# A change to a kernel

A Trainium2 kernel in raw Bass. Each change is traced through the code before it is run; then its result is given, and at the end why.

## The inputs

From the reference program:

~~~python
kernel_name = 'mk_vit_tower_cls_d1_tok_img1024_r4_9b7a0b'
~~~

The reference program's inputs, by name, type and shape:

~~~text
x: float32 [32, 3, 96, 96]
cls_tok: float32 [1, 1, 256]
L0_tok_W: float32 [768, 256]
L0_tok_b: float32 [256]
L0_tok_cls_token: float32 [1, 1, 256]
L0_tok_pos_embedding: float32 [1, 37, 256]
L0_tok_gamma: float32 [256]
L0_tok_beta: float32 [256]
L0_attn_W_in: float32 [256, 256]
L0_attn_W_k: float32 [256, 256]
L0_attn_W_v: float32 [256, 256]
L0_attn_W_q: float32 [256, 256]
L0_attn_W_beta: float32 [256, 256]
L0_attn_b_beta: float32 [8, 32]
L0_attn_W_out: float32 [256, 256]
L0_ffn_wq: float32 [256, 256]
L0_ffn_wk: float32 [256, 256]
L0_ffn_wv: float32 [256, 256]
L0_ffn_wo: float32 [256, 256]
L0_ffn_w_router: float32 [256, 8]
L0_ffn_wg: float32 [8, 256, 704]
L0_ffn_wu: float32 [8, 256, 704]
L0_ffn_wd: float32 [8, 704, 256]
L0_ffn_g1: float32 [256]
L0_ffn_g2: float32 [256]
~~~

## The kernel

This version passes the check below. Parts that the changes do not touch are left out, as marked.

~~~python
from contextlib import ExitStack
import concourse.bass as bass
from concourse import mybir
from concourse.alu_op_type import AluOpType as ALU
ACT = mybir.ActivationFunctionType
AX = mybir.AxisListType
F32 = mybir.dt.float32
BF16 = mybir.dt.bfloat16
ds = bass.ds
P = 128
IMAGES = 32
PATCHES = 36
T = PATCHES + 2
E = 256
EC = E // P
DPATCH = 768
DC = DPATCH // P
PAIRS = IMAGES // 2
SLOT = 64
TOKENS = IMAGES * T
NH_CELL, NCELL = 8, 32
B4 = P // NCELL
B8 = IMAGES // B4
CHUNK = B8 * T
HEADS, DH = 16, 16
HG = HEADS // EC
EXPERTS = 8
HID = 704
TOPK = 2
TILES = (TOKENS * TOPK + EXPERTS * (P - 1)) // P
PARTS = 3
EPS_LN = 1e-5
EPS_RMS = 1e-6
class Mem:
# ... lines 35 to 37 left out
    def __enter__(self):
        self.stack.__enter__()
        return self
    def __exit__(self, *a):
        return self.stack.__exit__(*a)
    def sb(self, name, shape, dt=F32):
        return self.stack.enter_context(self.nc.sbuf_tensor(name, shape, dt))
    def sem(self, name):
# ... lines 46 to 52 stand in the diff
        w = m.sb("tok_w", [P, DC, E])
        xt = m.sb("tok_x", [P, GROUP, DC, P])
        pos, bias = m.sb("tok_pos", [P, E]), m.sb("tok_bias", [P, E])
        gamma, beta = m.sb("tok_gamma", [P, E]), m.sb("tok_beta", [P, E])
        add = m.sb("tok_add", [P, E])
        n1, n2 = m.sb("tok_normed", [P, GROUP, E]), m.sb("tok_scaled", [P, GROUP, E])
        stats, stats2 = m.sb("tok_stats", [P, GROUP, 6]), m.sb("tok_stats2", [P, GROUP, 6])
        mv = m.sb("tok_mv", [P, 2, GROUP, 2])
        ve, sd, rs = m.sb("tok_ve", [P, 2, GROUP]), m.sb("tok_sd", [P, 2, GROUP]), m.sb("tok_rs", [P, 2, GROUP])
        z = m.sb("tok_z", [P, GROUP, E])
        w_in, tab_in = m.sem("w_in"), m.sem("tab_in")
        x_in = [m.sem(f"x_in{s}") for s in range(GROUP)]
        add_ready, proj_done, h_ready, stats_ready, mv_ready = (m.sem(n) for n in (
            "add_ready", "proj_done", "h_ready", "stats_ready", "mv_ready"))
        ve_ready, sd_ready, rs_ready = m.sem("ve_ready"), m.sem("sd_ready"), m.sem("rs_ready")
        n_ready, g_ready, h0_ready = m.sem("n_ready"), m.sem("g_ready"), m.sem("h0_ready")
        stats2_ready, mv2_ready = m.sem("stats2_ready"), m.sem("mv2_ready")
        z_ready, zt_done, zt_out = m.sem("z_ready"), m.sem("zt_done"), m.sem("zt_out")
        block = m.stack.enter_context(nc.Block())
        @block.sync
        def _(sp):
            sp.dma_start(w[:], d["tok_W"]).then_inc(w_in, 16)
            for s in range(GROUP):
                sp.dma_start(xt[:, s], d["xT"][s]).then_inc(x_in[s], 16)
# ... lines 77 to 82 stand in the diff
                    sp.dma_start(xt[:, s], d["xT"][ds(GROUP * g + s, 1)].rearrange("a p c n -> (a p) c n")
                                 ).then_inc(x_in[s], 16)
        @block.tensor
        def _(pe):
            def project(g, first):
                for s in range(GROUP):
                    pe.wait_ge(x_in[s], 16 * g + 16)
                    if not first:
# ... lines 91 to 94 left out
            def turn(g, first):
                for s in range(GROUP):
                    pe.wait_ge(z_ready, GROUP * g + s + 1)
                    if not first:
                        pe.wait_ge(zt_out, GROUP * g + (s + 1 - GROUP))
                    for c in range(EC):
                        mm = pe.transpose(ps[:, GROUP + s, c * P:(c + 1) * P], z[:, s, c * P:(c + 1) * P], ident[:])
                    mm.then_inc(zt_done, 1)
# ... lines 103 to 106 left out
            turn(0, True)
            with pe.Fori(2, GROUPS) as g:
                project(g, False)
                turn(g - 1, False)
            turn(GROUPS - 1, False)
        @block.vector
        def _(dve):
            dve.wait_ge(tab_in, 80)
            dve.tensor_tensor(add[:], pos[:], bias[:], ALU.add).then_inc(add_ready, 1)
            dve.wait_ge(add_ready, 1)
            def alone(sem, value):
                dve.wait_ge(add_ready, 1)
                dve.wait_ge(sem, value)
            def inverse_deviation(k, g, source, st_ready, ready):
                alone(st_ready, GROUP * g + GROUP)
                for s in range(GROUP):
                    dve.bn_aggr(mv[:, k, s], source[:, s]).then_inc(ready, 1)
                dve.wait_ge(ready, GROUP * g + GROUP)
                dve.tensor_scalar(ve[:, k], mv[:, k, :, 1], EPS_LN, None, ALU.add).then_inc(ve_ready, 1)
                dve.wait_ge(sd_ready, 2 * g + k + 1)
                dve.reciprocal(rs[:, k], sd[:, k]).then_inc(rs_ready, 1)
                dve.wait_ge(rs_ready, 2 * g + k + 1)
            def group(g, first):
                for s in range(GROUP):
                    dve.wait_ge(proj_done, GROUP * g + s + 1)
                    dve.tensor_tensor(row(h_all, GROUP * g + s), ps[:, s, 0:E], add[:], ALU.add).then_inc(h_ready, 1)
                alone(h_ready, GROUP * g + GROUP)
                for s in range(GROUP):
                    dve.bn_stats(stats[:, s], row(h_all, GROUP * g + s)).then_inc(stats_ready, 1)
                inverse_deviation(0, g, stats, stats_ready, mv_ready)
                for s in range(GROUP):
                    dve.tensor_scalar(n1[:, s], row(h_all, GROUP * g + s), mv[:, 0, s, 0:1], rs[:, 0, s:s + 1],
                                      ALU.subtract, ALU.mult).then_inc(n_ready, 1)
                for s in range(GROUP):
                    dve.wait_ge(n_ready, GROUP * g + s + 1)
                    dve.tensor_tensor(n2[:, s], n1[:, s], gamma[:], ALU.mult).then_inc(g_ready, 1)
                for s in range(GROUP):
                    dve.wait_ge(g_ready, GROUP * g + s + 1)
                    dve.tensor_tensor(row(h_all, GROUP * g + s), n2[:, s], beta[:], ALU.add).then_inc(h0_ready, 1)
                alone(h0_ready, GROUP * g + GROUP)
                for s in range(GROUP):
                    dve.bn_stats(stats2[:, s], row(h_all, GROUP * g + s)).then_inc(stats2_ready, 1)
                inverse_deviation(1, g, stats2, stats2_ready, mv2_ready)
                for s in range(GROUP):
                    if not first:
                        dve.wait_ge(zt_done, GROUP * g + (s + 1 - GROUP))
                    dve.tensor_scalar(z[:, s], row(h_all, GROUP * g + s), mv[:, 1, s, 0:1], rs[:, 1, s:s + 1],
                                      ALU.subtract, ALU.mult).then_inc(z_ready, 1)
# ... lines 155 to 158 left out
        def _(act):
            def deviations(g):
                for k in range(2):
                    act.wait_ge(ve_ready, 2 * g + k + 1)
                    act.activation(sd[:, k], ve[:, k], ACT.Sqrt).then_inc(sd_ready, 1)
            def copy_out(g):
                for s in range(GROUP):
                    act.wait_ge(zt_done, GROUP * g + s + 1)
                    src = ps[:, GROUP + s, 0:E].rearrange("q (c i t) -> q c i t", c=EC, i=2)
                    for c in range(EC):
                        cp = act.activation(pair_columns(zT, GROUP * g + s)[:, c], src[:, c, :, 0:T], ACT.Copy)
                    cp.then_inc(zt_out, 1)
            deviations(0)
            with act.Fori(1, GROUPS) as g:
# ... lines 173 to 228 stand in the diff
            def product(w, src, bank, n, c):
                for k in range(EC):
# ... lines 231 to 330 stand in the diff
    LAST = T - 1
    with Mem(nc, "scan") as m:
        S = [m.sb(f"state{a}", [P, N]) for a in range(2)]
        Pb = [m.sb(f"s_times_kn{a}", [P, N]) for a in range(2)]
        Qb = [m.sb(f"s_times_q{a}", [P, N]) for a in range(2)]
        Tb = [m.sb(f"beta_s{a}", [P, N]) for a in range(2)]
        bsb = [m.sb(f"beta_sb{a}", [P, N]) for a in range(2)]
# ... lines 338 to 342 left out
        p_ready, r_done, u_ready, a_ready, s_ready, q_ready, o_done, t_ready = (
            [m.sem(f"{n}{a}") for a in range(2)] for n in (
                "p_ready", "r_done", "u_ready", "a_ready", "s_ready", "q_ready", "o_done", "t_ready"))
        beta_done, beta_ready, v1_done, o_out = (m.sem(n) for n in ("beta_done", "beta_ready", "v1_done", "o_out"))
        row_in, stored = ([m.sem(f"{n}{s}") for s in range(2)] for n in ("row_in", "stored"))
        zeroed, row_zeroed, const_in = m.sem("zeroed"), m.sem("row_zeroed"), m.sem("const_in")
        block = m.stack.enter_context(nc.Block())
# ... lines 350 to 365 left out
        def _(sp):
            for t, src in ((sel, "part_rows_to_block"), (neg, "minus_block_ones"), (osel, "block_sum_to_row")):
                sp.dma_start(t[:], d[src]).then_inc(const_in, 16)
            rows = v_rows.rearrange("(g b t) (a n) -> a g b t n", g=B4, t=T, a=PARTS)
            def load(t, s):
                for a in range(PARTS):
                    sp.dma_start(vrow[B4 * a:B4 * a + B4, s].rearrange("q b k m -> q b (k m)"),
                                 rows[a][:, :, ds(t, 1), :].rearrange("g b t n -> g b (t n)")).then_inc(row_in[s], 16)
            def store(t, s):
                for k in range(4):
                    sp.dma_start(o_rows.rearrange("(g k b) t n -> k g b t n", g=B4, k=4)[k][:, :, ds(t, 1), :]
                                 .rearrange("g b t n -> g b (t n)"), obuf[4 * k:4 * k + 4, s]).then_inc(stored[s], 16)
# ... lines 378 to 380 left out
            def cycle(c, s, i=None):
                if i is not None or c >= 2:
                    sp.wait_ge(o_out, c - 1)
                    store(c - 2, s)
# ... lines 385 to 391 left out
        def _(pool):
            def cycle(c, s, i=None):
                for a in range(2):
                    pool.wait_ge(beta_ready, 2 * c + 1 + a)
                    if i is None and c == 0:
                        pool.wait_ge(zeroed, 2)
                    else:
                        pool.wait_ge(s_ready[a], c)
                    pool.tensor_tensor(Tb[a][:], bsb[a][:], S[a][:], ALU.mult).then_inc(t_ready[a], 1)
            cycles(pool, cycle, last=LAST)
        @block.scalar
        def _(act):
            def beta_copy(a, c, first):
# ... lines 405 to 407 left out
                act.activation(bsb[a][:], ps[:, 4:6, :].rearrange("q n x -> q (n x)"), ACT.Copy).then_inc(beta_ready, 1)
            def tanh(a, n):
                act.wait_ge(a_ready[a], n)
                act.activation(S[a][:], Tb[a][:], ACT.Tanh).then_inc(s_ready[a], 1)
# ... lines 412 to 429 left out
        def _(dve):
# ... lines 431 to 436 left out
            def s_kn(a, c, first):
                if not first:
                    dve.wait_ge(s_ready[a], c)
                dve.tensor_tensor(st(Pb[a][:]), st(S[a][:]), vec(kn, c, a), ALU.mult).then_inc(p_ready[a], 1)
            def s_q(a, t, first):
# ... lines 442 to 444 left out
                dve.tensor_tensor(st(Qb[a][:]), st(S[a][:]), vec(qn, t, a), ALU.mult).then_inc(q_ready[a], 1)
            def update(a, t):
                dve.wait_ge(r_done[a], t + 1)
                dve.tensor_tensor(D(a), D(a), vec(kn, t, a), ALU.mult).then_inc(u_ready[a], 1)
                dve.wait_ge(u_ready[a], t + 1)
                dve.wait_ge(t_ready[a], t + 1)
                dve.tensor_tensor(Tb[a][:], ps[:, 2 * a:2 * a + 2, :].rearrange("q n x -> q (n x)"), Tb[a][:],
                                  ALU.add).then_inc(a_ready[a], 1)
# ... lines 453 to 466 left out
        def _(pe):
            pe.wait_ge(const_in, 48)
            def rows(kind, a, s, bank, more):
# ... lines 470 to 484 left out
            def cycle(c, s, i=None):
                front, back = i is not None or c <= LAST, i is not None or c >= 1
                if front:
# ... lines 488 to 490 left out
                    rows(1, 1, s, 4, False).then_inc(beta_done, 1)
# ... lines 492 to 496 left out
                if front:
                    if back:
                        pe.wait_ge(a_ready[1], c)
                    rows(0, 1, s, 2, True).then_inc(v1_done, 1)
                if i is not None or c < LAST:
# ... lines 502 to 506 left out
                    rows(1, 0, 1 - s, 4, False).then_inc(beta_done, 1)
# ... lines 508 to 514 left out
            rows(1, 0, 0, 4, False).then_inc(beta_done, 1)
# ... lines 516 to 519 left out
def ring(eng, step, count=PAIRS):
# ... lines 521 to 525 left out
def cell_output_stage(nc, d, ps, o_pad, h_all, xh_all, xnT, ident, wd, w_late, x_slots):
    GROUP = 4
    GROUPS = PAIRS // GROUP
    CT, Y, XT = 0, 2, 6
    with Mem(nc, "cell_output") as m:
# ... lines 531 to 541 left out
        (w_in, zeroed, zero_ready, emptied, th_ready, a_ready, c_ready, ct_done, ct_out, y_done, h_ready, st_ready,
         mv_ready, ve_ready, sd_ready, rs_ready, xh_ready, vr_ready, ms_ready, rm_ready, rr_ready, xn_ready, xt_done,
         xt_out) = (
            m.sem(n) for n in (
# ... lines 546 to 548 left out
        o_in = [m.sem("o_in_first"), m.sem("o_in_rest")]
        block = m.stack.enter_context(nc.Block())
# ... lines 551 to 553 left out
        def _(sp):
# ... lines 555 to 565 left out
            sp.dma_start(x_slots.rearrange("(n q) e -> q n e", q=P),
                         zero[:].rearrange("q (a e) -> q a e", a=1).broadcast_to([P, TILES, E])).then_inc(emptied, 16)
            sp.wait_ge(emptied, 16)
        @block.scalar
        def _(act):
            def tanh(g, first):
                act.wait_ge(o_in[0 if first else 1], 32 if first else 32 * (GROUPS - 1))
                for s in range(GROUP):
                    if not first:
                        act.wait_ge(a_ready, GROUP * g + (s + 1 - GROUP))
                    act.activation(th[:, s], row(o, GROUP * g + s), ACT.Tanh, scale=0.5).then_inc(th_ready, 1)
            def copy_cell(g, first):
                for s in range(GROUP):
# ... lines 579 to 581 left out
                    act.activation(cellT[:, s], bank(CT, s), ACT.Copy).then_inc(ct_out, 1)
            def copy_xn(g):
                for s in range(GROUP):
                    act.wait_ge(xt_done, GROUP * g + s + 1)
                    src = bank(XT, s).rearrange("q (c i t) -> q c i t", c=EC, i=2)
                    for c in range(EC):
                        cp = act.activation(pair_columns(xnT, GROUP * g + s)[:, c], src[:, c, :, 0:T], ACT.Copy,
                                            scale=g1[:, c:c + 1])
                    cp.then_inc(xt_out, 1)
            def roots(g):
                act.wait_ge(ve_ready, g + 1)
                act.activation(sd[:], ve[:], ACT.Sqrt).then_inc(sd_ready, 1)
                act.wait_ge(ms_ready, g + 1)
                act.activation(rm[:], ms[:], ACT.Sqrt).then_inc(rm_ready, 1)
# ... lines 596 to 610 left out
        def _(pe):
            def turn(g, first):
                for s in range(GROUP):
                    pe.wait_ge(c_ready, GROUP * g + s + 1)
                    if not first or s >= 2:
                        pe.wait_ge(ct_out, GROUP * g + s - 1)
                    for c in range(EC):
                        mm = pe.transpose(bank(CT, s)[:, c * P:(c + 1) * P], cell[:, s, c * P:(c + 1) * P], ident[:])
                    mm.then_inc(ct_done, 1)
            def product(g, first):
                for s in range(GROUP):
                    pe.wait_ge(ct_out, GROUP * g + s + 1)
                    if not first:
                        pe.wait_ge(h_ready, GROUP * g + (s + 1 - GROUP))
                    for c in range(EC):
                        mm = pe.matmul(ps[:, Y + s, 0:E], cellT[:, s, c * P:(c + 1) * P], wo[:, c, :],
                                       start=(c == 0), stop=(c == EC - 1))
                    mm.then_inc(y_done, 1)
# ... lines 629 to 648 left out
        def _(dve):
# ... lines 650 to 708 left out
def rotary_stage(nc, d, ps, xnT, qr, kr):
    NW = CHUNK
    cells = [(n, c) for n in range(TOKENS // NW) for c in range(EC)]
    with Mem(nc, "rotary") as m:
# ... lines 713 to 715 left out
        w_in, mm_done, t1_ready, t2_ready, r_ready = (m.sem(n) for n in (
            "w_in", "mm_done", "t1_ready", "t2_ready", "r_ready"))
        block = m.stack.enter_context(nc.Block())
        @block.sync
        def _(sp):
            for k, src in enumerate(("wq", "wk", "wq_perm", "wk_perm")):
                sp.dma_start(w[:, k], d[src]).then_inc(w_in, 16)
            sp.dma_start(cos[:], d["cos"]).then_inc(w_in, 16)
            sp.dma_start(sin[:], d["sin"]).then_inc(w_in, 16)
        @block.tensor
        def _(pe):
            pe.wait_ge(w_in, 96)
            for j, (n, c) in enumerate(cells):
                if j >= 2:
                    pe.wait_ge(t2_ready, 2 * j - 2)
                for k in range(4):
                    for e in range(EC):
                        mm = pe.matmul(ps[:, 4 * (j % 2) + k, 0:NW], w[:, k, e, c * P:(c + 1) * P],
                                       xnT[:, e, n * NW:(n + 1) * NW], start=(e == 0), stop=(e == EC - 1))
                mm.then_inc(mm_done, 1)
        @block.vector
        def _(dve):
            dve.wait_ge(w_in, 96)
            def tab(t):
                return t[:].rearrange("q (a t) -> q a t", a=1).broadcast_to([P, NW // T, T])
            for j, (n, c) in enumerate(cells):
                dve.wait_ge(mm_done, j + 1)
                if j >= 2:
                    dve.wait_ge(r_ready, 2 * j - 2)
                for k in range(2):
                    for t, table, bank, ready in ((t1, cos, k, t1_ready), (t2, sin, 2 + k, t2_ready)):
                        dve.tensor_tensor(t[:, j % 2, k].rearrange("q (a t) -> q a t", t=T),
                                          ps[:, 4 * (j % 2) + bank, 0:NW].rearrange("q (a t) -> q a t", t=T),
                                          tab(table), ALU.mult).then_inc(ready, 1)
        @block.gpsimd
        def _(pool):
            for j, (n, c) in enumerate(cells):
                for k, dst in enumerate((qr, kr)):
                    pool.wait_ge(t1_ready, 2 * j + k + 1)
                    pool.wait_ge(t2_ready, 2 * j + k + 1)
                    pool.tensor_tensor(dst[:, c, n * NW:(n + 1) * NW], t1[:, j % 2, k], t2[:, j % 2, k], ALU.add
                                       ).then_inc(r_ready, 1)
            pool.wait_ge(r_ready, 2 * len(cells))
def attention_stage(nc, d, ps, xnT, qr, kr, h_all, xh_all, ss, ident):
    W = HG * T
    with Mem(nc, "attention") as m:
# ... lines 762 to 782 left out
        block = m.stack.enter_context(nc.Block())
        PT, SC, VB, PV, AT, WO = 0, 2, 4, 5, 6, 7
# ... lines 785 to 795 left out
        def _(sp):
            for t, src in ((wv, "wv"), (wo, "wo"), (causal, "causal"), (hmask, "head_mask")):
                sp.dma_start(t[:], d[src]).then_inc(c_in, 16)
        @block.gpsimd
        def _(pool):
# ... lines 801 to 822 left out
        def _(pe):
# ... lines 824 to 878 left out
        def _(act):
            def cycle(c, s, loop):
# ... lines 881 to 889 left out
                if has(c, loop, 0):
# ... lines 891 to 895 left out
                    for k in range(2):
                        rows = slice(SLOT * k, SLOT * k + SLOT)
                        src = ps[rows, VB, :].rearrange("q (i h a e) -> q i h a e", i=2, a=2, e=DH)
# ... lines 899 to 914 left out
        def _(dve):
# ... lines 916 to 920 left out
            def cycle(c, s, loop):
# ... lines 922 to 928 left out
                if has(c, loop, 0):
# ... lines 930 to 933 left out
                    for e in range(EC):
                        add = dve.tensor_tensor(sc[:, s, HG * e:HG * e + HG],
# ... lines 936 to 957 left out
def router_stage(nc, d, ps, h_all, xh_all, ss, wg, wu, w_in, slot_hi, slot_lo, w_hi, w_lo, tile_expert, x_slots, ident):
    with Mem(nc, "router") as m:
# ... lines 960 to 970 left out
        before, allones = m.sb("rows_before", [P, P]), m.sb("all_ones", [P, P])
# ... lines 972 to 983 left out
        block = m.stack.enter_context(nc.Block())
        @block.sync
        def _(sp):
            for t, src in ((wr, "w_router"), (g2, "g2_rows"), (before, "rows_before"), (allones, "all_ones"),
                           (valid, "valid_rows"), (off, "off_slots"), (starts, "tile_starts"), (index, "tile_index")):
                sp.dma_start(t[:], d[src]).then_inc(c_in, 16)
            for e in range(EXPERTS):
                for t, src in ((wg, "wg"), (wu, "wu")):
                    sp.dma_start(t[:, e], d[src][e]).then_inc(w_in, 16)
        @block.gpsimd
        def _(pool):
            pool.wait_ge(slots_ready, 2)
            for p in range(PAIRS):
                for slot in (slot_hi, slot_lo):
                    pool.indirect_dma_start(x_slots, bass.IndirectOffsetOnAxis(ap=slot[:, p:p + 1], axis=0),
                                            xh_all[:, p, :], None, bounds_check=TILES * P - 1, oob_is_err=False
                                            ).then_inc(scattered, 16)
            pool.wait_ge(scattered, 16 * 2 * PAIRS)
        @block.tensor
        def _(pe):
            pe.wait_ge(c_in, 128)
            def turn(p, s, first):
                pe.wait_ge(xf_ready, p + 1)
                if not first:
                    pe.wait_ge(xt_out, p - 1)
                for c in range(EC):
                    mm = pe.transpose(ps[:, s, c * P:(c + 1) * P], xf[:, s, c * P:(c + 1) * P], ident[:])
                mm.then_inc(xt_done, 1)
                pe.wait_ge(xt_out, p + 1)
                if not first:
                    pe.wait_ge(l_ready, p - 1)
                for c in range(EC):
                    mm = pe.matmul(ps[:, 2 + s, 0:EXPERTS], xp[:, s, c, :], wr[:, c, :], start=(c == 0), stop=(c == EC - 1))
                mm.then_inc(l_done, 1)
            ring(pe, turn)
            pe.wait_ge(chosen_ready, 1)
            moving = chosen[:].rearrange("q p e -> q (p e)")
            pe.matmul(ps[:, 4, 0:P], before[:], moving, start=True, stop=True).then_inc(rank_done, 1)
            pe.matmul(ps[:, 5, 0:P], allones[:], moving, start=True, stop=True).then_inc(rank_done, 1)
        @block.scalar
        def _(act):
            act.wait_ge(ms_ready, 1)
            act.activation(rm[:], ms[:], ACT.Sqrt).then_inc(rm_ready, 1)
            def out(p, s, first):
                act.wait_ge(xt_done, p + 1)
                if not first:
                    act.wait_ge(l_done, p - 1)
                act.activation(xp[:, s].rearrange("q c n -> q (c n)"), ps[:, s, 0:E], ACT.Copy).then_inc(xt_out, 1)
            ring(act, out)
            act.wait_ge(chain, 2)
            act.activation(pb[:], lg[:], ACT.Exp).then_inc(e_ready, 1)
        @block.vector
        def _(dve):
# ... lines 1037 to 1047 left out
            def scaled(p, s, first):
                if not first:
                    dve.wait_ge(xt_done, p - 1)
                dve.scalar_tensor_tensor(out=xf[:, s], in0=row(xh_all, p), scalar=rr[:, ds(p, 1)], in1=g2[:],
                                         op0=ALU.mult, op1=ALU.mult).then_inc(xf_ready, 1)
            def logits(p, s):
                dve.tensor_scalar(row(xh_all, p), xf[:, s], 1.0, None, ALU.mult).then_inc(xs_ready, 1)
                dve.wait_ge(l_done, p + 1)
                dve.tensor_scalar(row(lg, p), ps[:, 2 + s, 0:EXPERTS], 1.0, None, ALU.mult).then_inc(l_ready, 1)
# ... lines 1057 to 1076 left out
            dve.wait_ge(e_ready, 1)
# ... lines 1078 to 1133 left out
def experts_stage(nc, d, ps, wg, wu, wd, w_in, tile_expert, x_slots, y_slots, ident):
# ... lines 1135 to 1137 left out
    G, U, HT, XT, Y = 0, 2, 4, 6, 7
    with Mem(nc, "experts") as m:
# ... lines 1140 to 1144 left out
        (xt_done, xt_out, gu_done, g_ready, h_ready, ht_done, ht_out, y_done, y_ready) = (m.sem(n) for n in (
            "xt_done", "xt_out", "gu_done", "g_ready", "h_ready", "ht_done", "ht_out", "y_done", "y_ready"))
        x_in, y_out = ([m.sem(f"{n}{s}") for s in range(2)] for n in ("x_in", "y_out"))
        block = m.stack.enter_context(nc.Block())
# ... lines 1149 to 1159 left out
        def _(sp):
            for s in range(2):
                sp.dma_start(x[:, s], tile(x_slots, s)).then_inc(x_in[s], 16)
            def cycle(c, s, loop):
                if loop or c + 2 < TILES:
                    sp.wait_ge(xt_done, c + 1)
                    sp.dma_start(x[:, s], tile(x_slots, c + 2)).then_inc(x_in[s], 16)
                if loop or c >= 1:
                    sp.wait_ge(y_ready, c)
                    sp.dma_start(tile(y_slots, c - 1), y[:, 1 - s]).then_inc(y_out[1 - s], 16)
            cycles(sp, cycle)
            for s in range(2):
                sp.wait_ge(y_out[s], 16 * (TILES // 2))
        @block.tensor
        def _(pe):
# ... lines 1175 to 1226 left out
        def _(act):
            def x_copy(t, s, first):
# ... lines 1229 to 1231 left out
                act.activation(xT[:, s], ps[:, XT, 0:E], ACT.Copy).then_inc(xt_out, 1)
            def cycle(c, s, loop):
                if loop or 1 <= c:
# ... lines 1235 to 1239 left out
                    act.activation(hT[0:TAIL, 1 - s, FULL], ps[0:TAIL, HT + FULL // 4, (FULL % 4) * P:(FULL % 4 + 1) * P],
                                   ACT.Copy).then_inc(ht_out, 1)
# ... lines 1242 to 1248 left out
                if loop or c + 1 < TILES:
# ... lines 1250 to 1253 left out
        def _(dve):
            def cycle(c, s, loop):
                if loop or c < TILES:
                    for k in range(2):
# ... lines 1258 to 1260 left out
                        dve.tensor_tensor(h[:, s, k * HALF:(k + 1) * HALF], ps[:, U + k, 0:HALF],
                                          g[:, s, k * HALF:(k + 1) * HALF], ALU.mult).then_inc(h_ready, 1)
# ... lines 1263 to 1278 left out
            with dve.Fori(2, TILES // 2 - 1) as i:
# ... lines 1280 to 1282 left out
            for c in range(TILES - 2, TILES + 1):
                cycle(c, c % 2, False)
def combine_stage(nc, h_all, slot_hi, slot_lo, w_hi, w_lo, y_slots, out):
    RING = 4
    GROUP = 4
    with Mem(nc, "combine") as m:
        y = m.sb("y_rows", [P, 2, RING, E])
        zeroed, added = m.sem("zeroed"), [m.sem("added_hi"), m.sem("added_lo")]
        y_in = [m.sem(f"y_in{s}") for s in range(RING)]
        stored = m.sem("out_stored")
        block = m.stack.enter_context(nc.Block())
        @block.gpsimd
        def _(pool):
            pool.wait_ge(zeroed, 1)
            for p in range(PAIRS):
                if p >= RING:
                    pool.wait_ge(added[1], p - RING + 1)
                for k, slot in enumerate((slot_hi, slot_lo)):
                    pool.indirect_dma_start(y[:, k, p % RING], None, y_slots,
                                            bass.IndirectOffsetOnAxis(ap=slot[:, p:p + 1], axis=0),
                                            bounds_check=TILES * P - 1, oob_is_err=False).then_inc(y_in[p % RING], 16)
        @block.vector
        def _(dve):
            dve.memset(y[:].rearrange("q k s e -> q (k s e)"), 0.0).then_inc(zeroed, 1)
            for p in range(PAIRS):
                dve.wait_ge(y_in[p % RING], 32 * (p // RING) + 32)
                for k, w in enumerate((w_hi, w_lo)):
                    if k:
                        dve.wait_ge(added[0], p + 1)
                    dve.scalar_tensor_tensor(out=h_all[:, p], in0=y[:, k, p % RING], scalar=w[:, p:p + 1],
                                             in1=h_all[:, p], op0=ALU.mult, op1=ALU.add).then_inc(added[k], 1)
        @block.sync
        def _(sp):
            rows = out.rearrange("(p i t) e -> i t p e", i=2, t=T)
            for p in range(0, PAIRS, GROUP):
                sp.wait_ge(added[1], p + GROUP)
                for k in range(2):
                    sp.dma_start(rows[k][:, p:p + GROUP], h_all[SLOT * k:SLOT * k + T, p:p + GROUP]
                                 ).then_inc(stored, 16)
            sp.wait_ge(stored, 16 * 2 * PAIRS // GROUP)
def build(nc, d, out):
    v_rows = nc.dram_tensor("v_rows", (TOKENS, PARTS * 2 * E), BF16).ap()
    o_rows = nc.dram_tensor("o_rows", (IMAGES, T, E), F32).ap()
    x_slots = nc.dram_tensor("x_slots", (TILES * P, E), F32).ap()
    y_slots = nc.dram_tensor("y_slots", (TILES * P, E), F32).ap()
    with nc.psum_tensor("ps", [P, 8, 512], F32) as ps, Mem(nc) as m:
        ident = m.sb("ident", [P, P])
        h_all = m.sb("h_all", [P, PAIRS, E])
        w_in = m.sem("expert_w_in")
        with nc.cleanup_on_exit(), Mem(nc) as cell:
            kn = cell.sb("kn", [P, NH_CELL, CHUNK])
# ... lines 1334 to 1341 stand in the diff
        wd = m.sb("expert_wd", [P, EXPERTS, HID // P + 1, E])
        with Mem(nc) as att:
            xnT, qr, kr = (att.sb(n, [P, EC, TOKENS]) for n in ("xnT", "q_rot", "k_rot"))
            cell_output_stage(nc, d, ps, o_rows, h_all, xh_all, xnT, ident, wd, w_in, x_slots)
            rotary_stage(nc, d, ps, xnT, qr, kr)
            attention_stage(nc, d, ps, xnT, qr, kr, h_all, xh_all, ss, ident)
        wg, wu = (m.sb(n, [P, EXPERTS, EC, HID]) for n in ("expert_wg", "expert_wu"))
        slot_hi, slot_lo = (m.sb(n, [P, PAIRS], mybir.dt.int32) for n in ("slot_hi", "slot_lo"))
        w_hi, w_lo = m.sb("w_hi", [P, PAIRS]), m.sb("w_lo", [P, PAIRS])
        tile_expert = m.sb("tile_expert", [P, TILES], mybir.dt.int32)
        router_stage(nc, d, ps, h_all, xh_all, ss, wg, wu, w_in, slot_hi, slot_lo, w_hi, w_lo, tile_expert, x_slots,
                     ident)
        experts_stage(nc, d, ps, wg, wu, wd, w_in, tile_expert, x_slots, y_slots, ident)
        combine_stage(nc, h_all, slot_hi, slot_lo, w_hi, w_lo, y_slots, out)
def host_layout(np, bf16, inp):
# ... lines 1357 to 1366 left out
    def padded(rows):
        t = np.zeros((2, SLOT, E), np.float32)
        t[:, :T] = rows
# ... lines 1370 to 1377 left out
    a["W_in"], a["W_k"], a["W_q"] = (chunked(f[f"L0_attn_{n}"].T) for n in ("W_in", "W_k", "W_q"))
    a["W_vb"] = chunked(np.concatenate([f["L0_attn_W_v"].T, f["L0_attn_W_beta"].T], 1))
    a["W_out"] = chunked(f["L0_attn_W_out"].T)
    a["b_beta"] = np.ascontiguousarray(np.broadcast_to(f["L0_attn_b_beta"].reshape(1, E), (P, E)))
    perm = np.arange(E).reshape(HEADS, 2, DH // 2)[:, ::-1].reshape(E)
    for n in ("wq", "wk"):
# ... lines 1384 to 1393 left out
    a["ident"] = np.eye(P, dtype=np.float32)
    block = p // NCELL
    a["block_ones"] = (block[:, None] == block[None]).astype(np.float32)
    a["minus_block_ones"] = -a["block_ones"]
    osel = np.zeros((P, 4, P), np.float32)
    for k in range(4):
        osel[p, k, B4 * k + block] = 1.0
    a["block_sum_to_row"] = osel
    rows = (p[:, None] < PARTS * B4) & (p[:, None] % B4 == block[None])
    a["part_rows_to_block"] = rows.astype(bf16)
# ... lines 1404 to 1412 left out
    a["off_slots"] = np.where(valid, 0.0, TILES * P + 1.0 + p).astype(np.float32)[:, None]
    a["rows_before"] = (p[:, None] < p[None]).astype(np.float32)
    a["all_ones"] = np.ones((P, P), np.float32)
    a["tile_starts"] = np.ascontiguousarray(np.broadcast_to(P * np.arange(TOKENS // P + 1, dtype=np.float32),
                                                            (P, TOKENS // P + 1)))
    a["tile_index"] = np.ascontiguousarray(np.broadcast_to(np.arange(TILES, dtype=np.float32), (P, TILES)))
    a["head_mask"] = (p[:, None] // DH == np.arange(HG)[None]).astype(np.float32)
    return a
def kernel(**inputs):
# ... lines 1422 to 1427 left out
    d = {k: nc.dram_tensor(f"in_{k}", v.shape, mybir.dt.from_np(v.dtype), kind="ExternalInput").ap()
# ... lines 1429 to 1433 left out
~~~

## The check

Each version is built for the chip and then run in the instruction-level simulator with its race detector on. The run must end, and the outputs must be finite and agree with the reference within bounds. A version can fail by a data race, a semaphore race, a deadlock, NaN or inf, wrong values, a read of memory that it has not written, or a refusal by the build. The simulator fills memory that was never written with NaN and refuses most reads of bytes that still belong to an earlier tile.

## Change 1, to the kernel above

~~~diff
--- before.py
+++ after.py
@@ -46,7 +46,7 @@
         return self.nc.alloc_semaphore(f"{self.stage}_{name}")
 def pair_columns(ap, p, n=1):
     return ap[:, :, ds(p * 2 * T, 2 * T * n)].rearrange("q c (i t) -> q c i t", t=T)
-def tokens_stage(nc, d, ps, h_all, zT, ident):
+def tokens_stage(nc, d, ps, h_all, zT, ident, next_weights, next_in):
     GROUP = 4
     GROUPS = PAIRS // GROUP
     with Mem(nc, "tokens") as m:
@@ -77,6 +77,8 @@
             for t, src in ((pos, "t_pos"), (bias, "t_bias"), (gamma, "t_gamma"), (beta, "t_beta")):
                 sp.dma_start(t[:], d[src]).then_inc(tab_in, 16)
             sp.dma_start(ident[:], d["ident"]).then_inc(tab_in, 16)
+            for t, src in next_weights:
+                sp.dma_start(t[:], d[src]).then_inc(next_in, 16)
             with sp.Fori(1, GROUPS) as g:
                 for s in range(GROUP):
                     sp.wait_ge(proj_done, GROUP * g + (s + 1 - GROUP))
@@ -173,56 +175,57 @@
                 deviations(g)
                 copy_out(g - 1)
             copy_out(GROUPS - 1)
-def projections_stage(nc, d, ps, zT, kn, qn, v_rows):
+def projections_stage(nc, d, ps, zT, wt, wts_in, kn, qn, v_rows):
     TILES = -(-TOKENS // P)
     NV = 2 * E
+    RING = 4
+    PLAN = [(kind, int(i)) for kind, i in (u.split() for u in (
+        "v 0,v 1,v 2,k 0,v 3,v 4,v 5,k 1,v 6,v 7,k 2,v 8,v 9,k 3".split(",")))]
+    wi, wk, wq, wvb, bb, ones = wt
     with Mem(nc, "projections") as m:
-        wi, wk, wq = (m.sb(n, [P, EC, E]) for n in ("w_in_t", "w_k_t", "w_q_t"))
-        wvb = m.sb("w_vb_t", [P, EC, NV])
-        bb = m.sb("b_beta_rows", [P, E])
-        ones = m.sb("block_ones", [P, P])
         half = m.sb("tanh_half", [P, 2, CHUNK])
-        xpT = m.sb("xpT", [P, EC, TOKENS])
+        xpT = m.sb("xp2T", [P, EC, TOKENS])
         kT, qT = m.sb("kT", [P, EC, TOKENS]), m.sb("qT", [P, EC, TOKENS])
         sq = m.sb("k_squares", [P, 2, CHUNK])
         nrm = m.sb("k_norm", [P, EC, TOKENS])
-        vb = m.sb("vb", [P, 2, NV])
-        rest = m.sb("vb_rest", [P, 2, NV])
-        parts = m.sb("vb_parts", [P, 2, PARTS, NV], BF16)
-        (wts_in, mm_done, th_ready, xp2_ready, xp_ready, k_done, q_done, sq_ready, n2_done, n_ready, e_ready, r_ready,
+        vb = m.sb("vb", [P, RING, NV])
+        rest = m.sb("vb_rest", [P, RING, NV])
+        parts = m.sb("vb_parts", [P, RING, PARTS, NV], BF16)
+        (mm_done, th_ready, xp_ready, k_done, q_done, sq_ready, n2_done, n_ready, e_ready, r_ready,
          k_ready, kc_ready, qc_ready, turned, vb_done, bx_ready, bt_ready, b_ready, v_ready, p0_ready, r1_ready,
          p1_ready, p2_ready) = (m.sem(n) for n in (
-            "wts_in", "mm_done", "th_ready", "xp2_ready", "xp_ready", "k_done", "q_done", "sq_ready", "n2_done",
+            "mm_done", "th_ready", "xp_ready", "k_done", "q_done", "sq_ready", "n2_done",
             "n_ready", "e_ready", "r_ready", "k_ready", "kc_ready", "qc_ready", "turned", "vb_done", "bx_ready",
             "bt_ready", "b_ready", "v_ready", "p0_ready", "r1_ready", "p1_ready", "p2_ready"))
-        rows_out = [m.sem("rows_out0"), m.sem("rows_out1")]
+        rows_out = [m.sem(f"rows_out{s}") for s in range(RING)]
         block = m.stack.enter_context(nc.Block())
         cells = [(n, c) for n in range(B4) for c in range(EC)]
         def cols(n):
             return slice(n * CHUNK, (n + 1) * CHUNK)
+        def size(i):
+            return min(P, TOKENS - i * P)
         @block.sync
         def _(sp):
-            for t, src in ((wi, "W_in"), (wk, "W_k"), (wq, "W_q"), (wvb, "W_vb"), (bb, "b_beta"), (ones, "block_ones")):
-                sp.dma_start(t[:], d[src]).then_inc(wts_in, 16)
-            for h4 in range(B4):
-                for b4 in range(B4):
-                    if h4 == 0 and b4 == 0:
-                        sp.wait_ge(qc_ready, len(cells))
-                    sp.dma_start(qn[32 * b4:32 * b4 + 32, h4::B4, :], qT[32 * h4:32 * h4 + 32, :, cols(b4)]
+            def turn(dst, src, n, ready, count):
+                sp.wait_ge(ready, count)
+                for h4 in range(B4):
+                    sp.dma_start(dst[32 * n:32 * n + 32, h4::B4, :], src[32 * h4:32 * h4 + 32, :, cols(n)]
                                  ).then_inc(turned, 16)
-            sp.wait_ge(k_ready, 1)
-            for h4 in range(B4):
-                for b4 in range(B4):
-                    sp.dma_start(kn[32 * b4:32 * b4 + 32, h4::B4, :], kT[32 * h4:32 * h4 + 32, :, cols(b4)]
-                                 ).then_inc(turned, 16)
-            for i in range(TILES):
-                rows = min(P, TOKENS - i * P)
+            def store(i):
                 sp.wait_ge(p2_ready, i + 1)
-                sp.dma_start(v_rows[i * P:i * P + rows, :], parts[0:rows, i % 2].rearrange("p a n -> p (a n)")
-                             ).then_inc(rows_out[i % 2], 16)
+                sp.dma_start(v_rows[i * P:i * P + size(i), :], parts[0:size(i), i % RING].rearrange("p a n -> p (a n)")
+                             ).then_inc(rows_out[i % RING], 16)
+            for kind, i in PLAN:
+                if kind == "k":
+                    turn(qn, qT, i, qc_ready, EC * (i + 1))
+                    turn(kn, kT, i, k_ready, i + 1)
+                elif i >= 3:
+                    store(i - 3)
+            for i in range(TILES - 3, TILES):
+                store(i)
             sp.wait_ge(turned, 16 * 2 * B4 * B4)
-            sp.wait_ge(rows_out[0], 16 * ((TILES + 1) // 2))
-            sp.wait_ge(rows_out[1], 16 * (TILES // 2))
+            for s in range(RING):
+                sp.wait_ge(rows_out[s], 16 * len(range(s, TILES, RING)))
         @block.tensor
         def _(pe):
             pe.wait_ge(wts_in, 96)
@@ -231,100 +234,148 @@
                     mm = pe.matmul(ps[:, bank, 0:CHUNK], w[:, k, c * P:(c + 1) * P], src[:, k, cols(n)],
                                    start=(k == 0), stop=(k == EC - 1))
                 return mm
-            for j, (n, c) in enumerate(cells):
-                if j >= 2:
-                    pe.wait_ge(xp2_ready, j - 1)
-                product(wi, zT, j % 2, n, c).then_inc(mm_done, 1)
-            for j, (n, c) in enumerate(cells):
-                pe.wait_ge(xp_ready, 1)
-                if j >= 2:
-                    pe.wait_ge(qc_ready, j - 1)
-                product(wq, xpT, 2 + j % 2, n, c).then_inc(q_done, 1)
-            for j, (n, c) in enumerate(cells):
-                if j >= 2:
-                    pe.wait_ge(kc_ready, j - 1)
-                product(wk, xpT, 4 + j % 2, n, c).then_inc(k_done, 1)
-                pe.wait_ge(sq_ready, j + 1)
-                if j >= 2:
-                    pe.wait_ge(n_ready, j - 1)
-                pe.matmul(ps[:, 6 + j % 2, 0:CHUNK], ones[:], sq[:, j % 2, :], start=True, stop=True
-                          ).then_inc(n2_done, 1)
-            for i in range(TILES):
-                rows = min(P, TOKENS - i * P)
+            def values(i):
                 if i < 2:
-                    pe.wait_ge(xp2_ready, len(cells))
+                    pe.wait_ge(xp_ready, len(cells) - 1 + i)
                 else:
                     pe.wait_ge(bx_ready, i - 1)
                     pe.wait_ge(v_ready, i - 1)
                 for k in range(EC):
-                    mm = pe.matmul(ps[0:rows, i % 2, :], xpT[:, k, i * P:i * P + rows], wvb[:, k, :],
+                    mm = pe.matmul(ps[0:size(i), i % 2, :], xpT[:, k, i * P:i * P + size(i)], wvb[:, k, :],
                                    start=(k == 0), stop=(k == EC - 1))
                 mm.then_inc(vb_done, 1)
+            def keys_queries(n):
+                for c in range(EC):
+                    j = EC * n + c
+                    if j >= 2:
+                        pe.wait_ge(qc_ready, j - 1)
+                    product(wq, xpT, 2 + j % 2, n, c).then_inc(q_done, 1)
+                for c in range(EC):
+                    j = EC * n + c
+                    if j >= 2:
+                        pe.wait_ge(kc_ready, j - 1)
+                    product(wk, xpT, 4 + j % 2, n, c).then_inc(k_done, 1)
+                for c in range(EC):
+                    j = EC * n + c
+                    pe.wait_ge(sq_ready, j + 1)
+                    if j >= 2:
+                        pe.wait_ge(n_ready, j - 1)
+                    pe.matmul(ps[:, 6 + j % 2, 0:CHUNK], ones[:], sq[:, j % 2, :], start=True, stop=True
+                              ).then_inc(n2_done, 1)
+            for j, (n, c) in enumerate(cells):
+                if j >= 2:
+                    pe.wait_ge(xp_ready, j - 1)
+                product(wi, zT, j % 2, n, c).then_inc(mm_done, 1)
+            pe.wait_ge(xp_ready, len(cells))
+            for kind, i in PLAN:
+                (values if kind == "v" else keys_queries)(i)
         @block.scalar
         def _(act):
-            def root(j):
-                n, c = cells[j]
-                act.wait_ge(n2_done, j + 1)
-                act.activation(nrm[:, c, cols(n)], ps[:, 6 + j % 2, 0:CHUNK], ACT.Sqrt).then_inc(n_ready, 1)
+            def squash(i):
+                s, rows = i % RING, size(i)
+                act.wait_ge(vb_done, i + 1)
+                if i >= RING:
+                    act.wait_ge(r1_ready, i - RING + 1)
+                    act.wait_ge(p0_ready, i - RING + 1)
+                act.activation(vb[0:rows, s, 0:E], ps[0:rows, i % 2, 0:E], ACT.Copy, scale=0.5).then_inc(v_ready, 1)
+                act.wait_ge(bx_ready, i + 1)
+                act.activation(vb[0:rows, s, E:], vb[0:rows, s, E:], ACT.Tanh, scale=0.5).then_inc(bt_ready, 1)
+            def part0(i):
+                s, rows = i % RING, size(i)
+                act.wait_ge(b_ready, i + 1)
+                act.wait_ge(v_ready, i + 1)
+                if i >= RING:
+                    act.wait_ge(rows_out[s], 16 * (i // RING))
+                act.activation(parts[0:rows, s, 0], vb[0:rows, s], ACT.Copy).then_inc(p0_ready, 1)
+            def part1(i):
+                s, rows = i % RING, size(i)
+                act.wait_ge(r1_ready, i + 1)
+                act.activation(parts[0:rows, s, 1], rest[0:rows, s], ACT.Copy).then_inc(p1_ready, 1)
+            def keys_queries(n):
+                for c in range(EC):
+                    j = EC * n + c
+                    act.wait_ge(q_done, j + 1)
+                    act.activation(qT[:, c, cols(n)], ps[:, 2 + j % 2, 0:CHUNK], ACT.Copy, scale=0.5).then_inc(qc_ready, 1)
+                for c in range(EC):
+                    j = EC * n + c
+                    act.wait_ge(k_done, j + 1)
+                    if j >= 2:
+                        act.wait_ge(n2_done, j - 1)
+                    act.activation(sq[:, j % 2], ps[:, 4 + j % 2, 0:CHUNK], ACT.Square, scale=0.5).then_inc(sq_ready, 1)
+                    act.activation(kT[:, c, cols(n)], ps[:, 4 + j % 2, 0:CHUNK], ACT.Copy, scale=0.5).then_inc(kc_ready, 1)
+                for c in range(EC):
+                    j = EC * n + c
+                    act.wait_ge(n2_done, j + 1)
+                    act.activation(nrm[:, c, cols(n)], ps[:, 6 + j % 2, 0:CHUNK], ACT.Sqrt).then_inc(n_ready, 1)
             for j, (n, c) in enumerate(cells):
                 act.wait_ge(mm_done, j + 1)
                 if j >= 2:
-                    act.wait_ge(xp2_ready, j - 1)
+                    act.wait_ge(xp_ready, j - 1)
                 act.activation(half[:, j % 2], ps[:, j % 2, 0:CHUNK], ACT.Tanh, scale=0.5).then_inc(th_ready, 1)
-            for j, (n, c) in enumerate(cells):
-                act.wait_ge(q_done, j + 1)
-                act.activation(qT[:, c, cols(n)], ps[:, 2 + j % 2, 0:CHUNK], ACT.Copy).then_inc(qc_ready, 1)
-            for j, (n, c) in enumerate(cells):
-                act.wait_ge(k_done, j + 1)
-                if j >= 2:
-                    act.wait_ge(n2_done, j - 1)
-                act.activation(sq[:, j % 2], ps[:, 4 + j % 2, 0:CHUNK], ACT.Square).then_inc(sq_ready, 1)
-                act.activation(kT[:, c, cols(n)], ps[:, 4 + j % 2, 0:CHUNK], ACT.Copy).then_inc(kc_ready, 1)
-                if j >= 1:
-                    root(j - 1)
-            root(len(cells) - 1)
-            for i in range(TILES):
-                rows = min(P, TOKENS - i * P)
-                s = i % 2
-                act.wait_ge(bx_ready, i + 1)
-                act.activation(vb[0:rows, s, E:], vb[0:rows, s, E:], ACT.Tanh, scale=0.5).then_inc(bt_ready, 1)
-                act.wait_ge(b_ready, i + 1)
-                act.wait_ge(v_ready, i + 1)
+            for kind, i in PLAN:
+                if kind == "k":
+                    keys_queries(i)
+                    continue
+                squash(i)
+                if i >= 1:
+                    part0(i - 1)
                 if i >= 2:
-                    act.wait_ge(rows_out[s], 16 * (i // 2))
-                act.activation(parts[0:rows, s, 0], vb[0:rows, s], ACT.Copy).then_inc(p0_ready, 1)
-                act.wait_ge(r1_ready, i + 1)
-                act.activation(parts[0:rows, s, 1], rest[0:rows, s], ACT.Copy).then_inc(p1_ready, 1)
+                    part1(i - 2)
+            part0(TILES - 1)
+            part1(TILES - 2)
+            part1(TILES - 1)
         @block.vector
         def _(dve):
+            def biased(i):
+                s, rows = i % RING, size(i)
+                dve.wait_ge(vb_done, i + 1)
+                if i >= RING:
+                    dve.wait_ge(r1_ready, i - RING + 1)
+                    dve.wait_ge(p0_ready, i - RING + 1)
+                dve.scalar_tensor_tensor(out=vb[0:rows, s, E:], in0=ps[0:rows, i % 2, E:], scalar=0.5, in1=bb[0:rows],
+                                         op0=ALU.mult, op1=ALU.add).then_inc(bx_ready, 1)
+            def sigmoid(i):
+                s, rows = i % RING, size(i)
+                dve.wait_ge(bt_ready, i + 1)
+                dve.tensor_scalar(vb[0:rows, s, E:], vb[0:rows, s, E:], 0.5, 0.5, ALU.mult, ALU.add).then_inc(b_ready, 1)
+            def rest0(i):
+                s, rows = i % RING, size(i)
+                dve.wait_ge(p0_ready, i + 1)
+                if i >= RING:
+                    dve.wait_ge(p2_ready, i - RING + 1)
+                dve.tensor_tensor(rest[0:rows, s], vb[0:rows, s], parts[0:rows, s, 0], ALU.subtract).then_inc(r1_ready, 1)
+            def normalised(n):
+                dve.wait_ge(n_ready, EC * (n + 1))
+                dve.tensor_scalar(nrm[:, :, cols(n)], nrm[:, :, cols(n)], 1e-6, None, ALU.add).then_inc(e_ready, 1)
+                dve.wait_ge(e_ready, n + 1)
+                dve.reciprocal(nrm[:, :, cols(n)], nrm[:, :, cols(n)]).then_inc(r_ready, 1)
+                dve.wait_ge(r_ready, n + 1)
+                dve.wait_ge(kc_ready, EC * (n + 1))
+                dve.tensor_tensor(kT[:, :, cols(n)], kT[:, :, cols(n)], nrm[:, :, cols(n)], ALU.mult
+                                  ).then_inc(k_ready, 1)
             for j, (n, c) in enumerate(cells):
                 dve.wait_ge(th_ready, j + 1)
                 dve.scalar_tensor_tensor(out=xpT[:, c, cols(n)], in0=half[:, j % 2], scalar=1.0,
-                                         in1=ps[:, j % 2, 0:CHUNK], op0=ALU.add, op1=ALU.mult).then_inc(xp2_ready, 1)
-            dve.wait_ge(xp2_ready, len(cells))
-            dve.tensor_scalar(xpT[:], xpT[:], 0.5, None, ALU.mult).then_inc(xp_ready, 1)
-            dve.wait_ge(n_ready, len(cells))
-            dve.tensor_scalar(nrm[:], nrm[:], 1e-6, None, ALU.add).then_inc(e_ready, 1)
-            dve.wait_ge(e_ready, 1)
-            dve.reciprocal(nrm[:], nrm[:]).then_inc(r_ready, 1)
-            dve.wait_ge(r_ready, 1)
-            dve.wait_ge(kc_ready, len(cells))
-            dve.tensor_tensor(kT[:], kT[:], nrm[:], ALU.mult).then_inc(k_ready, 1)
+                                         in1=ps[:, j % 2, 0:CHUNK], op0=ALU.add, op1=ALU.mult).then_inc(xp_ready, 1)
+            for kind, i in PLAN:
+                if kind == "k":
+                    normalised(i)
+                    continue
+                biased(i)
+                if i >= 1:
+                    sigmoid(i - 1)
+                if i >= 2:
+                    rest0(i - 2)
+            sigmoid(TILES - 1)
+            rest0(TILES - 2)
+            rest0(TILES - 1)
+        @block.gpsimd
+        def _(pool):
             for i in range(TILES):
-                rows = min(P, TOKENS - i * P)
-                s = i % 2
-                dve.wait_ge(vb_done, i + 1)
-                if i >= 2:
-                    dve.wait_ge(p0_ready, i - 1)
-                dve.tensor_tensor(vb[0:rows, s, E:], ps[0:rows, s, E:], bb[0:rows], ALU.add).then_inc(bx_ready, 1)
-                dve.tensor_copy(vb[0:rows, s, 0:E], ps[0:rows, s, 0:E]).then_inc(v_ready, 1)
-                dve.wait_ge(bt_ready, i + 1)
-                dve.tensor_scalar(vb[0:rows, s, E:], vb[0:rows, s, E:], 0.5, 0.5, ALU.mult, ALU.add).then_inc(b_ready, 1)
-                dve.wait_ge(p0_ready, i + 1)
-                dve.tensor_tensor(rest[0:rows, s], vb[0:rows, s], parts[0:rows, s, 0], ALU.subtract).then_inc(r1_ready, 1)
-                dve.wait_ge(p1_ready, i + 1)
-                dve.tensor_tensor(parts[0:rows, s, 2], rest[0:rows, s], parts[0:rows, s, 1], ALU.subtract
-                                  ).then_inc(p2_ready, 1)
+                s, rows = i % RING, size(i)
+                pool.wait_ge(p1_ready, i + 1)
+                pool.tensor_tensor(parts[0:rows, s, 2], rest[0:rows, s], parts[0:rows, s, 1], ALU.subtract
+                                   ).then_inc(p2_ready, 1)
 def scan_stage(nc, d, ps, kn, qn, v_rows, o_rows):
     HALF = B8 // 2
     N = HALF * E
@@ -1334,8 +1385,12 @@
             qn = cell.sb("qn", [P, NH_CELL, CHUNK])
             with Mem(nc) as early:
                 zT = early.sb("zT", [P, EC, TOKENS])
-                tokens_stage(nc, d, ps, h_all, zT, ident)
-                projections_stage(nc, d, ps, zT, kn, qn, v_rows)
+                wi, wk, wq = (early.sb(n, [P, EC, E]) for n in ("w_in_t", "w_k_t", "w_q_t"))
+                wvb, bb, ones = early.sb("w_vb_t", [P, EC, 2 * E]), early.sb("b_beta_rows", [P, E]), early.sb("block_ones", [P, P])
+                wts_in = early.sem("projection_weights_in")
+                tokens_stage(nc, d, ps, h_all, zT, ident, (
+                    (wi, "W_in"), (wk, "W_k"), (wq, "W_q"), (wvb, "W_vb"), (bb, "b_beta"), (ones, "block_ones")), wts_in)
+                projections_stage(nc, d, ps, zT, (wi, wk, wq, wvb, bb, ones), wts_in, kn, qn, v_rows)
             scan_stage(nc, d, ps, kn, qn, v_rows, o_rows)
         xh_all = m.sb("xh_all", [P, PAIRS, E])
         ss = m.sb("hh_ss", [P, PAIRS])
~~~

### Trace

1. The hunks, in order.
   - `tokens_stage` gains `next_weights, next_in`. Its SP queue issues six more loads, with `then_inc(next_in, 16)`.
   - `projections_stage` takes the weight tiles and `wts_in` from outside. `RING = 4` and `PLAN` are new. `vb`, `rest` and `parts` go from 2 to 4 slots, and `rows_out` from 2 to 4 semaphores.
   - `xp2_ready` and the 0.5 pass over `xpT` go; 0.5 moves into the readers.
   - SP turns q and k per chunk and stores three tiles late.
   - PE, ACT and DVE follow `PLAN`. ACT copies v out of PSUM. Pool makes part 2.
   - `build` allocates the weights and `wts_in` in `early`.

2. Constants: TOKENS = 32*38 = 1216, CHUNK = 304, B4 = 4, 8 cells, TILES = 10. `size(9)` is 64. `PLAN` holds v 0..9 and k 0..3, each once.

3. Are the early loads safe across the stage boundary? The tiles live in `early`, which covers both stages, so nothing reuses their bytes. Six loads give 96, and PE still has `pe.wait_ge(wts_in, 96)`. DVE reads `bb` without its own wait, but `biased` waits on `vb_done`, incremented by PE after that wait. The 80 on `tab_in` is untouched. Space grows by 28-14 = 14 KiB in projections and 11.5 KiB in tokens. The projections tiles come to about 127 KiB, far below the roughly 208 KiB usable. Closed.

4. Are the values unchanged? `xpT` now holds (tanh+1)*ps, twice the old value. q and k copies use `scale=0.5`; Square with `scale=0.5` gives (0.5x)^2; v uses `scale=0.5`; beta is 0.5*ps + bb. Every reader is halved, and a factor of two is exact. `nrm` is used as before.

5. Cells phase. For j=2, PE waits `xp_ready` 1, so DVE has read bank 0. ACT rewriting `half[0]` waits 1 as well. DVE reads bank j%2 only after `th_ready`, hence after ACT. The last trip, j=7, waits 6. Then PE waits `xp_ready` 8 before any read of `xpT`. Ordered.

6. Keys and queries, chunk 0. PE writes banks 2, 3, 4, 5, then 6, 7 after `sq_ready` 1 and 2. ACT runs in the same order. At chunk 1, j=2: bank 2 waits `qc_ready` 1, bank 4 waits `kc_ready` 1, bank 6 waits `n_ready` 1, and `sq[0]` waits `n2_done` 1. `normalised(0)` waits `n_ready` 2 and `kc_ready` 2, touches only `cols(0)`, and increments `k_ready` to 1. `normalised(3)` waits 8 and 8. Its three steps on `nrm` are separated by `e_ready` and `r_ready`. Closed.

7. SP turns. `turn(qn, qT, 0, qc_ready, 2)` and `turn(kn, kT, 0, k_ready, 1)`: source and destination are both [32, 2, 304]. Total 4*2*4 = 32 DMAs, 512, against `16 * 2 * B4 * B4` = 512. Stores: 0..6 inside the plan, then 7, 8, 9. `rows_out` ends at 48, 48, 32, 32, matching `len(range(s, TILES, RING))`.

8. Can ring slots be overwritten early? Tile 4 reuses slot 0.
   - `biased(4)` and `squash(4)` wait `r1_ready` 1 and `p0_ready` 1, the two readers of `vb` slot 0.
   - `part0(4)` waits `rows_out[0]` 16. Store 0 follows `p2_ready` 1, hence `p1_ready` and `r1_ready`.
   - `rest0(4)` waits `p2_ready` 1, covering Pool's read of `rest` and, through `p1_ready`, ACT's.
   - `part1(4)` follows `part0(4)` on ACT, after the same store wait.

   A second store on one `rows_out` semaphore cannot begin before the first is seen: store 4 needs `part0(4)`, which needed 16. Tiles 8 and 9 wait 32. No mixed count.

9. In-place updates of `vb[..., E:]`: `bx_ready`, then Tanh, `bt_ready`, then sigmoid, `b_ready`, then `part0`. `part0` also waits ACT's own `v_ready`. `rest0` waits `p0_ready`, which implies both. Pool waits `p1_ready`, which implies `r1_ready`. All Pool operands are SBUF, and each core reads its own partitions. Tile 9 uses rows 0..63 throughout.

10. Is there a cycle? ACT at v1 needs `bx_ready` 2, first in DVE's v1, then `b_ready` 1 from `sigmoid(0)` in the same DVE step. ACT at v2 needs `r1_ready` 1 from DVE's v2 `rest0(0)`, which needs `p0_ready` 1 from ACT's v1. At k 0 ACT waits only on PE; DVE waits on ACT. SP holds at k 0 for `k_ready` 1 before store 0, while `part0(4)` needs store 0 only at v 5. At the tail, `sigmoid(9)` precedes `part0(9)`, and `rest0(8)` precedes `part1(8)`. PE at `values(2)` needs `bx_ready` 1 and `v_ready` 1, both from v0. No cycle.

11. The v/beta bank. ACT reads `ps[0:rows, i % 2, 0:E]` and DVE reads `ps[0:rows, i % 2, E:]`, each after `vb_done` i+1. At i=0 both may read bank 0, partitions 0..127, together. The old code did both reads on DVE. The Trainium skill's PSUM page says ScalarE-read with VectorE-read on one bank and quadrant raises `PSUM_COLLISION` on silicon, even at disjoint columns. This is therefore a real hardware hazard that nothing orders. For the check, the two reads write nothing, touch disjoint bytes, and cannot alter a value under ordinary race rules. Whether the detector counts a read beside a read as a bank conflict is not settled by the code. Write conflicts on these banks are closed: `values(i)` waits both `bx_ready` and `v_ready` at i-1.

12. Operands: Copy and Square with an immediate scale are ScalarE forms. `scalar_tensor_tensor` has one PSUM tensor input and one SBUF input. Stage end: SP's `rows_out` and `turned` waits imply the finish of every producer of `parts`, `kT` and `qT`.

13. Weighing. Values, slots, counts and progress all close. The one open risk is step 11, a read-read bank overlap, unsafe on hardware and a failure by data race if the detector covers it. A detector that needs a write in the pair lets it through. The riskiest new ring access, `part0(4)` into a slot still being stored, is closed by `act.wait_ge(rows_out[s], 16 * (i // RING))`. The forecast is a pass, with the bank overlap as the main doubt.

Verdict before the run: it passes the check (chance of passing: 60 in 100).

### Result

The version failed with a data race.

~~~text
PsumBankConflict: PSUM bank conflict (core 0): Activation READ(ps) and the earlier DVE READ(ps) both use PSUM bank 0, partitions 0-31, and nothing orders them: the earlier instruction is DVE instruction #170 and engine Activation is only synchronized with DVE instructions through #169.
Prior Instruction I-1025 : DVE TensorScalarPtr wait:S[projections_vb_done]>=1 out=[dt.float32@vb_set+256:[[2048, 128], [1, 256]]] in=[dt.float32@ps_set+256:[[4096, 128], [1, 256]], 0.5, dt.float32@b_beta_rows_set:[[256, 128], [1, 256]]] op0=AluOpType.mult reverse0=False op1=AluOpType.add reverse1=False apply_transpose=False is_tensor_scalar_addr=False is_scalar_tensor_tensor=True is_tensor_tensor_scan=False negate_second_output=False  update:S[projections_bx_ready]++1
Current Instruction I-837 : ACT Activation wait:S[projections_vb_done]>=1 out=[dt.float32@vb_set:[[2048, 128], [1, 256]]] in=[dt.float32@ps_set:[[4096, 128], [1, 256]], 0, 0.5, 0] func=ActivationFunctionType.Copy  update:S[projections_v_ready]++1
~~~

## Trying a fix

Step 11 found this fault. "Activation READ(ps)" is the Copy in `squash(0)`; "DVE instruction #170" is the read in `biased(0)`. Both wait only `vb_done` 1, on bank 0, partitions 0-31. Moving the Copy's following `bx_ready` wait ahead of it orders them.

~~~diff
--- before.py
+++ after.py
@@ -278,6 +278,6 @@
                     act.wait_ge(r1_ready, i - RING + 1)
                     act.wait_ge(p0_ready, i - RING + 1)
+                act.wait_ge(bx_ready, i + 1)
                 act.activation(vb[0:rows, s, 0:E], ps[0:rows, i % 2, 0:E], ACT.Copy, scale=0.5).then_inc(v_ready, 1)
-                act.wait_ge(bx_ready, i + 1)
                 act.activation(vb[0:rows, s, E:], vb[0:rows, s, E:], ACT.Tanh, scale=0.5).then_inc(bt_ready, 1)
             def part0(i):
~~~

ACT now reads bank `i % 2` only after `biased(i)`. The next DVE read of that bank follows `values(i + 2)`, which waits for `v_ready` i+1. `biased(i)` never needs the Copy of the same tile, so no cycle arises. No count or space changes. The cells phase already orders its shared reads by `th_ready`. A second fault hidden behind this early stop remains the main risk. Chance of passing: 88 in 100.

The patched version passed the check.

The run confirms that the moved wait orders the two reads for the race detector and that the version ends with the right values; it was not run on a chip. The patch cures the fault: `bx_ready` is raised by the DVE read itself. It gives up the overlap of the Copy with the `biased` of the same tile. The Tanh behind it waited for `bx_ready` already.

## Why change 1 failed

The deciding rule stands on the Trainium skill's PSUM page: two engines may not touch one bank and quadrant at once, reads against reads included. The kernel before the change had DVE do both reads, the bias add and then `dve.tensor_copy`, so no second engine was involved.

A chip would be harmed where the reads overlap: the page measures status 1004 and wrong data for such reads. The failing version was not run on a chip.

The trace in hindsight. Step 11 found the right pair, cited the PSUM page, and then weakened the finding: "the two reads write nothing, touch disjoint bytes, and cannot alter a value under ordinary race rules". It left open, without support, that a detector might need a write in the pair. The trace limits the claim that no value changes to the check; it would be false for a chip, where the page reports that colliding readers mostly get wrong data.

The printed order in `squash` settled that nothing separates the reads: Copy first, `act.wait_ge(bx_ready, i + 1)` second. Step 13 then counted an unordered pair as a mere doubt and forecast a pass.

The recounted numbers hold: 14 and 11.5 KiB of growth, about 127 KiB in all, 512 for `turned`, and 48, 48, 32, 32 for `rows_out`. The patched version passed, so the check found no second fault behind the first.

To carry over. When a change puts two accesses to one PSUM bank and 32-partition quadrant on different engines, check that completion semaphores order them, even if both only read and their columns are disjoint. A shared wait on the producing matmul does not order them.
